# A change to a kernel

A Trainium2 kernel in raw Bass. Each change is traced through the code before it is run; then its result is given, and at the end why.

## The inputs

From the reference program:

~~~python
kernel_name = 'mk_adaln_attn_ffn_d1_seqx_r4_e9f8de'
~~~

The reference program's inputs, by name, type and shape:

~~~text
x: float32 [4, 512, 512]
cond_2048: float32 [4, 512]
L0_cond_coupling: float32 [512, 512]
L0_cond_bias: float32 [512]
L0_attn_Wqkv_w: float32 [1536, 512]
L0_attn_Wqkv_b: float32 [1536]
L0_cond2_ada_w: float32 [512, 3072]
L0_cond2_ada_b: float32 [3072]
L0_cond2_qkv_w: float32 [512, 6144]
L0_cond2_qkv_b: float32 [6144]
L0_cond2_out_w: float32 [2048, 512]
L0_cond2_out_b: float32 [512]
L0_cond2_ffn_w1: float32 [512, 2048]
L0_cond2_ffn_b1: float32 [2048]
L0_cond2_ffn_w2: float32 [2048, 512]
L0_cond2_ffn_b2: float32 [512]
L0_ffn_up_weight: float32 [2048, 512]
L0_ffn_down_weight: float32 [512, 2048]
L0_ffn_up_scale: float32 [2048]
L0_ffn_down_scale: float32 [512]
L0_ffn_output_scale: float32 [1]
~~~

## The kernel

This version passes the check below. Parts that the changes do not touch are left out, as marked.

~~~python
from contextlib import ExitStack
import numpy as np
import concourse.bass as bass
from concourse import mybir
F32 = mybir.dt.float32
F32R = mybir.dt.float32r
F16 = mybir.dt.float16
BF16 = mybir.dt.bfloat16
ALU = mybir.AluOpType
ACT = mybir.ActivationFunctionType
AX = mybir.AxisListType
P = 128
B, T, D = 4, 512, 512
C = D // P
TOK = B * T
TT = T // P
# ... lines 17 to 23 left out
SCALE = 8192.0
# ... lines 25 to 28 left out
    def __init__(self, sem, start=0):
        self.sem, self.now = sem, start
# ... lines 31 to 35 left out
TURN_AT, CHUNK, GROUPS_FROM, GROUPS0 = 8, 64, 4, 12
CHUNKS = T // CHUNK
H0, DH0 = 16, 32
STATE_SCALE, TURN_SCALE = 64.0, 256.0
PRODUCTS = ((0, 0), (0, 1), (1, 0))
KEY_SCALE = float(1.0 / np.sqrt(D // 16))
def scan_phase(nc, io, x_dram, u_dram, swapped_dram, v_dram, held):
    sems = []
    with ExitStack() as ctx:
        def sb(n, s, d): return ctx.enter_context(nc.sbuf_tensor(n, s, d))
        def ps(n): return ctx.enter_context(nc.psum_tensor(n, [P, 512], F32))
        def sem(n):
            sems.append(nc.alloc_semaphore(n))
            return sems[-1]
        xT = sb("xT", [P, C, B, T], F32)
        drive = sb("drive", [P, C, B, T], F32)
# ... lines 52 to 60 left out
        bias_s = sb("bias_s", [P, C], F32)
# ... lines 62 to 70 left out
        net = sb("net", [P, C, B], F32)
        cub = sb("cub", [P, C, B], F32)
        slope = sb("slope", [P, C, B], F32)
        known = sb("known", [P, STAGES, C, B], F32)
        twice = sb("twice", [P, C, B], F32)
        thirds = sb("thirds", [P, STAGES - 1, C, B], F32)
        mix = sb("mix", [P, C, B, 3], F32)
        gq = sb("gq", [P, 2, C, B], F32)
        gp = sb("gp", [P, 4, C, B], F32)
        drive_now = sb("drive_now", [P, C, B], F32)
        factors = sb("factors", [P, 5, C, B], F32)
        p_sum = sb("p_sum", [P, C, B], F32)
        banks = [ps(f"bank{i}") for i in range(4)]
        ada_bank, fill_bank = ps("ada_bank"), ps("fill_bank")
        turn_bank = [fill_bank, ps("turn_bank")]
        wq = wT[:, :, :, :].rearrange("p i c d -> p (i c d)").bitcast(F16).rearrange("p (a c n) -> p a c n", a=2, c=C)
        less_identity = sb("less_identity", [P, P], F16)
        states = sb("states", [P, 2, 2, C, B, CHUNK], F16)
        state = sb("state", [P, 2, C, B], F32)
        u_out = sb("u_out", [P, 2 * C, B * CHUNK], F32)
        v_out = sb("v_out", [P, 2, H0, DH0 + 1], F32)
        qk_bias = sb("qk_bias", [P, 2 * C], F32)
        ada = held["ada"]
        ada_bias = sb("ada_bias", [P, ADA], F32)
# ... lines 95 to 100 stand in the diff
        s_th = sem("s_th")
        s_tf = sem("s_tf")
        s_tl = sem("s_tl")
        s_mm = sem("s_mm")
        s_rate = sem("s_rate")
        s_net, s_third, s_psum, s_p = sem("s_net"), sem("s_third"), sem("s_psum"), sem("s_p")
        s_dve, s_pool = sem("s_dve"), sem("s_pool")
        s_now, s_factors, s_v_ones = sem("s_now"), sem("s_factors"), sem("s_v_ones")
        s_kept = sem("s_kept")
        s_table = sem("s_table")
        s_x_out, s_ada_bias, s_ada, s_ada_done = sem("s_x_out"), sem("s_ada_bias"), sem("s_ada"), sem("s_ada_done")
        s_ada_w = [sem(f"s_ada_w{i}") for i in range(ADA_SLOTS)]
        s_wq = [sem(f"s_wq{i}") for i in range(4)]
        s_qk_bias, s_key, s_turned, s_free, s_whi, s_rest = [sem("s_" + n) for n in ("qk_bias", "key", "turned", "free", "whi", "rest")]
        s_split, s_group, s_u, s_less, s_held = [sem("s_" + n) for n in ("split", "group", "u_out", "less", "held")]
        block = ctx.enter_context(nc.Block())
        x_tiles = io["x"].rearrange("b (i r p) d -> (b i) p r d", p=P, r=2)
        PAIRS = B * TT // 2
        WT = 3 * D // P
        UNSCALE = 1.0 / (STATE_SCALE * TURN_SCALE)
        FREE_TURNS = 2 * WT
        STORES = 9 * C + 4
        def chunk_of(t):
            c, at = t // CHUNK, t % CHUNK - GROUPS_FROM
            return c, at // 4 if c >= 1 and 0 <= at < 4 * GROUPS0 else None, at % 4
        def store_swapped(queue, c, g, parts):
            of = u_out[:, 2 * g:2 * g + 2, :].rearrange("p e (b t) -> p (e b) t", b=B)
            for i in parts:
                to = 16 * (i ^ 1)
                queue.dma_start(swapped_dram[to:to + 16, 2 * g * B:(2 * g + 2) * B, c * CHUNK:(c + 1) * CHUNK],
                                of[16 * i:16 * i + 16]).then_inc(s_u, 16)
        @block.sync
        def _(sp):
            sp.dma_start(coup[:, :, :], io["L0_cond_coupling"].rearrange("(c p) k -> p c k", p=P)).then_inc(s_coup, 16)
            for j in range(PAIRS):
# ... lines 136 to 142 stand in the diff
                if m >= 4:
                    sp.wait_ge(s_turned, m - 3)
                sp.dma_start(rows[:, m % 4, :], w_tiles[m]).then_inc(s_wq[m % 4], 16)
            sp.wait_ge(s_tr, C + 2 * PAIRS)
            for m in range(4):
                load_weights(m)
            with nc.allow_non_contiguous_dma(reason="bias values, once"):
                sp.dma_start(qk_bias[:, :], io["L0_attn_Wqkv_b"][0:2 * D].rearrange("(m p) -> p m", p=P)).then_inc(s_qk_bias, 16)
                sp.dma_start(ada_bias[:, :], io["L0_cond2_ada_b"].rearrange("(m p) -> p m", p=P)).then_inc(s_ada_bias, 16)
            ada_w_view = io["L0_cond2_ada_w"].rearrange("(c p) n -> p c n", p=P)
            def load_ada(e):
                if e >= ADA_SLOTS:
# ... lines 155 to 161 stand in the diff
                load_weights(m)
            for e in range(ADA_SLOTS, ADA // ADA_PER):
                load_ada(e)
            def store_qk(c, g):
                of = u_out[:, 2 * g:2 * g + 2, :].rearrange("p e (b t) -> p (e b) t", b=B)
                sp.dma_start(u_dram[:, 2 * g * B:(2 * g + 2) * B, c * CHUNK:(c + 1) * CHUNK], of).then_inc(s_u, 16)
            sp.wait_ge(s_v_ones, 1)
            def store_v(c, pair):
                for b in range(2):
                    sp.dma_start(v_dram[2 * pair + b, c * CHUNK:(c + 1) * CHUNK, :], v_out[CHUNK * b:CHUNK * b + CHUNK, pair].rearrange("p h n -> p (h n)")).then_inc(s_u, 16)
            for c in range(CHUNKS - 1):
                sp.wait_ge(s_free, FREE_TURNS + GROUPS0 * (c + 1))
                for g in range(C):
                    store_qk(c, g)
                    store_swapped(sp, c, g, range(8))
                for pair in range(2):
                    store_v(c, pair)
                if c == 0:
                    sp.wait_ge(s_ada_done, ADA)
                    sp.dma_start(held["bias_rows"][0:48, :], io["L0_cond2_qkv_b"].rearrange("(m p) -> m p", p=P)).then_inc(s_held, 16)
                    sp.dma_start(held["bias_rows"][48:52, :], io["L0_cond2_out_b"].rearrange("(m p) -> m p", p=P)).then_inc(s_held, 16)
                    sp.dma_start(held["bias_rows"][52:56, :], io["L0_cond2_ffn_b2"].rearrange("(m p) -> m p", p=P)).then_inc(s_held, 16)
                    qkv_w = io["L0_cond2_qkv_w"].rearrange("(c p) n -> p c n", p=P)
                    for x in range(2):
                        sp.dma_start(held["raw_qk"][:, x], qkv_w[:, :, x * INNER:x * INNER + DH1]).then_inc(s_held, 16)
                    sp.dma_start(held["raw_vo"], qkv_w[:, :, 2 * INNER:2 * INNER + 512]).then_inc(s_held, 16)
                    with nc.allow_non_contiguous_dma(reason="2048 bias values, once"):
# ... lines 189 to 192 left out
                    sp.dma_start(held["sin"], io["const_sin"]).then_inc(s_held, 16)
                    sp.dma_start(held["x"], x_dram[:, :, 0, :]).then_inc(s_held, 16)
                    with nc.allow_non_contiguous_dma(reason="512 bias values, once"):
                        sp.dma_start(held["v_bias"], io["L0_attn_Wqkv_b"][2 * D:3 * D].rearrange("(m p) -> p m", p=P)).then_inc(s_held, 16)
            done = FREE_TURNS + GROUPS0 * (CHUNKS - 1)
            for g in range(C):
                sp.wait_ge(s_free, done + 2 * g + 2)
                store_qk(CHUNKS - 1, g)
                store_swapped(sp, CHUNKS - 1, g, range(4))
            for pair in range(2):
                sp.wait_ge(s_free, done + 2 * C + 2 * pair + 2)
                store_v(CHUNKS - 1, pair)
            sp.wait_ge(s_held, 16 * 13)
            sp.wait_ge(s_u, 16 * STORES * CHUNKS)
        @block.scalar
        def _(act):
            act.dma_start(identity[:, :], io["const_identity"]).then_inc(s_small, 16)
            act.dma_start(cond_rows[:, :], io["cond_2048"]).then_inc(s_small, 16)
            with nc.allow_non_contiguous_dma(reason="512 bias values, once"):
                act.dma_start(bias_c[:, :], io["L0_cond_bias"].rearrange("(c p) -> p c", p=P)).then_inc(s_small, 16)
            act.wait_ge(s_small, 48)
            act.activation(less_identity[:, :], identity[:, :], ACT.Copy, scale=-1.0 / TURN_SCALE).then_inc(s_less, 1)
            act.wait_ge(s_pre, 1)
            act.activation(scratch[:, 4:8], scratch[:, 0:4], ACT.Tanh).then_inc(s_table, 1)
# ... lines 217 to 227 stand in the diff
                    act.wait_ge(s_group, GROUPS0 * (c - 1))
                act.wait_ge(s_clip, t + 1)
                act.activation(states[:, c % 2, 0, :, :, at], q[:, :, :], ACT.Copy, scale=STATE_SCALE / SCALE)
                if t >= 3:
                    act.wait_ge(s_split, t - 2)
                act.activation(state[:, t % 2], q[:, :, :], ACT.Copy, scale=STATE_SCALE / SCALE).then_inc(s_kept, 1)
            def one_step(t, behind=None):
                for s in range(STAGES):
                    u = s % 2
                    for half, at in enumerate(HALVES):
                        act.wait_ge(s_q, t * 2 * STAGES + (2 * s + half + 1))
                        act.activation(tanh_parts[:, u, at, :, 0], ys[:, s, at, :, 2], ACT.Tanh, scale=1.0 / SCALE).then_inc(s_th, 1)
                        act.activation(tanh_full[:, u, at], ys[:, s, at, :, 2], ACT.Tanh, scale=1.0 / SCALE).then_inc(s_tf, 1)
                    if s == 0 and t >= 1:
                        keep(t)
                    if behind is not None:
                        behind(s)
            def ada_block(m):
                act.activation(ada[:, m, :], ada_bank[:, m * B:(m + 1) * B], ACT.Identity, bias=ada_bias[:, m:m + 1]).then_inc(s_ada_done, 1)
            def turned_part(m, half, part):
                if part == 0:
                    act.wait_ge(s_turned, m + 1)
                else:
                    act.wait_ge(s_rest, m + 1)
                of = turn_bank[m % 2][:, half * 2 * P:(half + 1) * 2 * P].rearrange("p (c n) -> p c n", c=2)
                act.activation(wq[:, part, 2 * half:2 * half + 2, m * P:(m + 1) * P], of, ACT.Copy,
                               scale=TURN_SCALE).then_inc(s_whi if part == 0 else s_free, 1)
            def take_qk(m, bank):
                act.activation(u_out[:, m % C * 2 + m // C, :], bank[:, 0:B * CHUNK], ACT.Identity, bias=qk_bias[:, m:m + 1],
                               scale=UNSCALE if m < C else UNSCALE * KEY_SCALE).then_inc(s_free, 1)
            def take_v(pair, n, bank):
                heads = slice(n * H0 // 2, (n + 1) * H0 // 2)
                act.activation(v_out[:, pair, heads, 0:DH0], bank[:, 0:2 * P].rearrange("p (h n) -> p h n", n=DH0), ACT.Copy,
                               scale=UNSCALE).then_inc(s_free, 1)
            def take(c, g):
                act.wait_ge(s_group, GROUPS0 * (c - 1) + g + 1)
                if g == 0 and c >= 2:
                    act.wait_ge(s_u, 16 * STORES * (c - 1))
                if g < 2 * C:
                    take_qk(g, fill_bank)
                else:
                    take_v((g - 2 * C) // 2, g % 2, fill_bank)
            act.wait_ge(s_w, 2)
            for t in range(T):
                m, part = (t - TURN_AT - 1) // 2, (t - TURN_AT - 1) % 2
                first = (t - ADA_AT - ADA) * 2
# ... lines 274 to 280 stand in the diff
                else:
                    one_step(t)
                if t == TURN_AT + 2 * WT + 1:
                    act.wait_ge(s_qk_bias, 16)
                    act.activation(qk_bias[:, C:2 * C], qk_bias[:, C:2 * C], ACT.Copy, scale=KEY_SCALE).then_inc(s_key, 1)
                    act.wait_ge(s_key, 1)
                c, g, at = chunk_of(t)
                if g is not None and at == 3:
                    take(c, g)
            keep(T)
            done = GROUPS0 * (CHUNKS - 1)
            act.wait_ge(s_u, 16 * STORES * (CHUNKS - 1))
            for j in range(GROUPS0):
                act.wait_ge(s_group, done + j + 1)
                if j < 2 * C:
                    take_qk(j // 2 + j % 2 * C, banks[j % 4])
                else:
                    take_v((j - 2 * C) // 2, j % 2, banks[j % 4])
                if j % 2 == 1 and 0 <= j // 2 - 1 < C:
                    act.wait_ge(s_free, FREE_TURNS + done + j - 1)
                    store_swapped(act, CHUNKS - 1, j // 2 - 1, range(4, 8))
        @block.tensor
        def _(pe):
            pe.wait_ge(s_small, 48)
            pe.wait_ge(s_coup, 16)
            for k in range(C):
                for m in range(C):
                    last = pe.matmul(banks[k][:, m * P:(m + 1) * P], coup[:, m, k * P:(k + 1) * P], identity[:, :],
                                     is_transpose=True, start=(m == 0), stop=(m == C - 1), skip_group_check=True)
                last.then_inc(s_tr, 1)
# ... lines 311 to 322 stand in the diff
            last.then_inc(s_tr, 1)
            pe.wait_ge(s_w, 3)
            pe.wait_ge(s_ones, 1)
            def ada_part(m, k):
                e = m // ADA_PER
                if m % ADA_PER == 0 and k == 0:
                    pe.wait_ge(s_ada_w[e % ADA_SLOTS], 16 * (e // ADA_SLOTS + 1))
                at = m % ADA_PER * P
                last = pe.matmul(ada_bank[:, m * B:(m + 1) * B], ada_w[e % ADA_SLOTS][:, k, at:at + P], condT[:, k, :],
                                 start=(m == 0 and k == 0), stop=(m == ADA - 1 and k == C - 1), skip_group_check=True)
                if k == C - 1:
                    last.then_inc(s_ada, 1)
            def turn(m, c):
                if c == 0:
                    pe.wait_ge(s_wq[m % 4], 16 * (m // 4 + 1))
                    if m >= 2:
                        pe.wait_ge(s_free, 2 * (m - 1))
                last = pe.matmul(turn_bank[m % 2][:, c * P:(c + 1) * P], rows[:, m % 4, c * P:(c + 1) * P], identity[:, :],
                                 start=(c == 0), stop=False, skip_group_check=True)
                if c == C - 1:
                    last.then_inc(s_turned, 1)
            def less_high(m):
                pe.wait_ge(s_whi, 2 * m + 2)
                pe.matmul(turn_bank[m % 2][:, :].rearrange("p (c n) -> p c n", c=C), less_identity[:, :], wq[:, 0, :, m * P:(m + 1) * P],
                          start=False, stop=True, skip_group_check=True).then_inc(s_rest, 1)
            def qk_product(c, x, bank, m):
                k, (a, b) = x // 3, PRODUCTS[x % 3]
                return pe.matmul(bank[:, 0:B * CHUNK], wq[:, a, k, m], states[:, c % 2, b, k].rearrange("p b t -> p (b t)"),
# ... lines 351 to 365 left out
            def one_step(t, behind=None):
                for s in range(STAGES):
                    u, w_of = s % 2, WEIGHTS_OF[s]
                    out = banks[2 * u:2 * u + 2]
                    def low_blocks(outputs, inputs):
                        for m in outputs:
                            sums = out[m // 2][:, (m % 2) * 3 * B:(m % 2 + 1) * 3 * B].rearrange("p (b n) -> p b n", n=3)
                            for k in inputs:
                                pe.matmul(sums[:, :, 2], w_lo[:, w_of, k, m * P:(m + 1) * P], tanh_parts[:, u, k, :, 0],
                                          start=(m % 2 == 0 and k == 0), stop=False, skip_group_check=True)
                    def high_blocks(outputs, inputs):
                        for m in outputs:
                            sums = out[m // 2][:, (m % 2) * 3 * B:(m % 2 + 1) * 3 * B].rearrange("p (b n) -> p b n", n=3)
                            for k in inputs:
                                last = pe.matmul(sums[:, :, 1:3], w_hi[:, w_of, k, m * P:(m + 1) * P], tanh_parts[:, u, k],
                                                 start=False, stop=(m % 2 == 1 and k == C - 1), skip_group_check=True)
                        return last
                    pe.wait_ge(s_th, t * 2 * STAGES + (2 * s + 1))
                    low_blocks((0, 1, 2, 3), (0, 1))
                    pe.wait_ge(s_th, t * 2 * STAGES + (2 * s + 2))
                    low_blocks((0, 1, 2, 3), (2, 3))
                    pe.wait_ge(s_tl, t * 2 * STAGES + (2 * s + 1))
                    high_blocks((0, 1), (0, 1))
                    pe.wait_ge(s_tl, t * 2 * STAGES + (2 * s + 2))
                    high_blocks((0, 1), (2, 3)).then_inc(s_mm, 1)
                    high_blocks((2, 3), (0, 1, 2, 3)).then_inc(s_mm, 1)
                    if behind is not None:
                        behind(s)
            def plain(first, count):
                with pe.Fori(0, count // PE_UNROLL) as steps:
                    for i in range(PE_UNROLL):
                        one_step(steps * PE_UNROLL + (i + first))
            plain(0, TURN_AT)
            for t in range(TURN_AT, ADA_AT):
                m, odd = (t - TURN_AT) // 2, (t - TURN_AT) % 2
                if odd:
                    one_step(t, lambda s: less_high(m) if s == STAGES - 1 else None)
                else:
                    one_step(t, lambda s: turn(m, s))
            for m in range(ADA):
                one_step(ADA_AT + m, lambda s: ada_part(m, s))
            plain(ADA_AT + ADA, CHUNK - ADA_AT - ADA)
            pe.wait_ge(s_free, FREE_TURNS)
            for c in range(1, CHUNKS):
                at, free = c * CHUNK, FREE_TURNS + GROUPS0 * (c - 1)
                plain(at, GROUPS_FROM)
                at += GROUPS_FROM
                pe.wait_ge(s_split, c * CHUNK)
                with pe.Fori(0, 2 * C) as m:
                    for i in range(4):
                        one_step(m * 4 + (at + i), behind(i, lambda x: qk_product(c - 1, x, fill_bank, bass.ds(m * P, P)), m + free))
                at, free = at + 8 * C, free + 2 * C
                for pair in range(2):
                    with pe.Fori(0, 2) as n:
                        for i in range(4):
                            one_step(n * 4 + (at + i),
                                     behind(i, lambda x: v_product(c - 1, x, fill_bank, pair, bass.ds(n * (2 * P) + 2 * D, 2 * P)), n + free))
                    at, free = at + 8, free + 2
                plain(at, (c + 1) * CHUNK - at)
            pe.wait_ge(s_q, T * 2 * STAGES + 2)
            for j in range(GROUPS0):
                if j >= 4:
                    pe.wait_ge(s_free, FREE_TURNS + GROUPS0 * (CHUNKS - 1) + j - 3)
                if j == 0:
                    pe.wait_ge(s_split, T)
                for x in range(12):
                    if j < 2 * C:
                        m = j // 2 + j % 2 * C
                        last = qk_product(CHUNKS - 1, x, banks[j % 4], slice(m * P, (m + 1) * P))
                    else:
                        at = 2 * D + j % 2 * 2 * P
                        last = v_product(CHUNKS - 1, x, banks[j % 4], (j - 2 * C) // 2, slice(at, at + 2 * P))
                last.then_inc(s_group, 1)
        @block.vector
        def _(v):
            v.memset(scratch[:, 0:4], 0.0).then_inc(s_pre, 1)
            v.wait_ge(s_small, 48)
            v.tensor_scalar(bias_s[:, :], bias_c[:, :], SHIFT_P, SCALE, ALU.subtract, ALU.mult).then_inc(s_bias, 1)
            for k in range(C):
                v.wait_ge(s_tr, k + 1)
                for i, gain in enumerate((H, 2 * H, H / 3)):
                    v.tensor_scalar(wT[:, i, k, :], banks[k][:, :], gain * SCALE, None, ALU.mult).then_inc(s_ev, 1)
            v.wait_ge(s_ev, 3 * C)
# ... lines 449 to 458 stand in the diff
            v.wait_ge(s_w, 3)
            v.memset(mix[:, :, :, 0], 0.0)
            v.memset(mix[:, :, :, 2], 1.0)
            v.tensor_scalar(p[:, :, :], condT[:, :, :], SHIFT_P, SCALE, ALU.subtract, ALU.mult).then_inc(s_p, 1)
            for i in range(4):
                last = v.memset(banks[i][:, 0:C // 2 * B * 3], 1.0)
            last.then_inc(s_ones, 1)
            v.tensor_scalar(ys[:, 0, :, :, 2], condT[:, :, :], SCALE, None, ALU.mult).then_inc(s_q, 2)
            v.wait_ge(s_q, 2)
            v.wait_ge(s_ones, 1)
            n = 0
            marks = {}
            def own(name, ins):
                nonlocal n
                ins.then_inc(s_dve, 1)
                n += 1
                marks[name] = n
            def after(name):
                if name in marks:
                    v.wait_ge(s_dve, marks[name])
            def stt(out, in0, scalar, in1, op0=ALU.mult, op1=ALU.add):
                return v.scalar_tensor_tensor(out=out, in0=in0, scalar=scalar, in1=in1, op0=op0, op1=op1)
            def low_part(t, s, half):
                u, at = s % 2, HALVES[half]
                v.wait_ge(s_tf, t * 2 * STAGES + (2 * s + half + 1))
                v.tensor_tensor(tanh_parts[:, u, at, :, 1], tanh_full[:, u, at], tanh_parts[:, u, at, :, 0],
                                ALU.subtract).then_inc(s_tl, 1)
            def result(t, s, between=None):
                u, to = s % 2, (s + 1) % STAGES
                for half, at in enumerate(HALVES):
                    v.wait_ge(s_mm, t * 2 * STAGES + (2 * s + half + 1))
                    if half == 0 and s != 2:
                        after("base")
                    v.tensor_tensor_scan(ys[:, to, at].rearrange("p c b n -> p (c b n)"), mix[:, at].rearrange("p c b n -> p (c b n)"),
                                         banks[2 * u + half][:, 0:C // 2 * B * 3], 0.0, ALU.mult, ALU.add).then_inc(s_q, 1)
                    if half == 0 and between is not None:
                        between()
            def cubed(y, gain=1.0):
                own("cub", stt(cub[:, :, :], y, -gain / (3.0 * SCALE * SCALE), y, ALU.mult, ALU.mult))
# ... lines 498 to 503 left out
            def stage_0(t):
                v.wait_ge(s_q, t * 2 * STAGES + 2)
                v.tensor_scalar(q[:, :, :], ys[:, 0, :, :, 2], -CLAMP * SCALE, CLAMP * SCALE, ALU.max, ALU.min).then_inc(s_clip, 1)
# ... lines 507 to 555 left out
            def stage_3(t):
# ... lines 557 to 560 left out
                low_part(t, 3, 1)
                sloped(y3, THIRD + GAIN[3])
                v.wait_ge(s_psum, t + 1)
                own("moved", stt(p_new[:, :, :], rate[:, 3], EPSILON * H / 3, p_sum[:, :, :]))
                after("slope")
                own("base", v.tensor_tensor(mix[:, :, :, 1], slope[:, :, :], known[:, 3], ALU.add))
                after("moved")
                v.tensor_scalar(p[:, :, :], p_new[:, :, :], (-CLAMP - SHIFT_P) * SCALE, (CLAMP - SHIFT_P) * SCALE,
                                ALU.max, ALU.min).then_inc(s_p, 1)
                result(t, 3)
            for t in range(T):
                stage_0(t)
                stage_1(t)
                stage_2(t)
                stage_3(t)
            v.wait_ge(s_q, T * 2 * STAGES + 2)
            v.tensor_scalar(q[:, :, :], ys[:, 0, :, :, 2], -CLAMP * SCALE, CLAMP * SCALE, ALU.max, ALU.min).then_inc(s_clip, 1)
        @block.gpsimd
        def _(g):
            f = EPSILON * H / 3
            values = [1 - 4 * THIRD, H / 3, f, 2 * f]
            by_rest, by_third_h, by_f, by_two_f = [factors[:, i] for i in range(len(values))]
            for i, value in enumerate(values):
                last = g.memset(factors[:, i], value)
# ... lines 585 to 591 stand in the diff
            def own(ins):
                nonlocal n
                ins.then_inc(s_pool, 1)
                n += 1
                return n
            def after(mark):
                g.wait_ge(s_pool, mark)
            def state_low(t, of, c, at):
                g.wait_ge(s_kept, t)
                high, low = [states[:, c % 2, part, :, :, bass.ds(at, 1)].rearrange("p c b o -> p c (b o)") for part in (0, 1)]
                tt(low, state[:, of], high, ALU.subtract).then_inc(s_split, 1)
            def one_step(t, low=None):
                g.tensor_copy(drive_now[:, :, :], drive[:, :, :, bass.ds(t, 1)].rearrange("p c b o -> p c (b o)")).then_inc(s_now, 1)
                g.wait_ge(s_now, t + 1)
                g.wait_ge(s_p, t + 1)
                tt(net[:, :, :], drive_now[:, :, :], p[:, :, :], ALU.subtract).then_inc(s_net, 1)
                g.wait_ge(s_clip, t + 1)
                g.wait_ge(s_rate, t * 3 + 1)
                own(tt(gq[:, 0], q[:, :, :], by_rest, ALU.mult))
                g.wait_ge(s_net, t + 1)
                of_net = own(tt(gq[:, 1], net[:, :, :], by_third_h, ALU.mult))
                if low is not None:
                    state_low(t, *low)
                after(of_net)
                tt(thirds[:, 0], gq[:, 0], gq[:, 1], ALU.add).then_inc(s_third, 1)
                g.wait_ge(s_rate, t * 3 + 2)
                own(tt(gp[:, 0], rate[:, 0], by_f, ALU.mult))
                g.wait_ge(s_rate, t * 3 + 3)
                both = own(tt(gp[:, 1], rate[:, 1], rate[:, 2], ALU.add))
                after(both)
                both = own(tt(gp[:, 2], gp[:, 1], by_two_f, ALU.mult))
                after(both)
                both = own(tt(gp[:, 3], gp[:, 2], gp[:, 0], ALU.add))
                after(both)
                tt(p_sum[:, :, :], gp[:, 3], p[:, :, :], ALU.add).then_inc(s_psum, 1)
            def settle():
                nonlocal n
                g.sem_clear(s_pool)
# ... lines 630 to 635 stand in the diff
                with g.Fori(0, CHUNK // UNROLL - 1) as steps:
                    settle()
                    for i in range(UNROLL):
                        one_step(steps * UNROLL + (c * CHUNK + UNROLL + i), (i % 2, c, steps * UNROLL + (UNROLL + i - 1)))
            state_low(T, T % 2, CHUNKS - 1, CHUNK - 1)
    nc.clear_and_free_semaphores(sems)
    nc.all_engine_barrier()
PARTS = (0, 1)
def product(pe, out, weight, activation, chunks):
    n = 0
    for k in range(chunks):
        for a, b in PRODUCTS:
            last = pe.matmul(out, weight(a, k), activation(b, k), start=(n == 0), stop=(n == 3 * chunks - 1))
            n += 1
    return last
M0 = D // P
NEG_INF = -10000.0
ROUND_TILES = ((0, 1), (2,), (3,))
ROUND_BLOCKS = [[(i, j) for i in tiles for j in range(i + 1)] for tiles in ROUND_TILES]
ROUNDS = B * M0 * 3
class Tile:
    def __init__(self, n):
        self.n, self.row, self.g, self.of_k = n, n // (2 * M0), n // 2 % M0, n % 2 == 1
        self.m = M0 + self.g if self.of_k else self.g
# ... lines 660 to 671 left out
def causal_phase(nc, io, x_dram, u_dram, swapped_dram, v_dram, xa_dram, held):
    sems = []
    with ExitStack() as ctx:
        def sb(n, s, d=F32): return ctx.enter_context(nc.sbuf_tensor(n, s, d))
        def sem(n):
            sems.append(nc.alloc_semaphore(n))
            return sems[-1]
        def ps(n): return ctx.enter_context(nc.psum_tensor(n, [P, 512], F32))
# ... lines 680 to 688 left out
        val = sb("val", [P, 2, TT, H0, DH0 + 1])
# ... lines 690 to 695 left out
        tokens = sb("o_tokens", [P, TT, D])
# ... lines 697 to 794 left out
        def _(pe):
# ... lines 796 to 836 left out
            def turn_back(row, c):
# ... lines 838 to 841 left out
                for i in range(TT):
                    last = pe.matmul(turn_bank[use % 2][:, i * P:(i + 1) * P], tokens[:, i, c * P:(c + 1) * P], identity[:, :],
                                     is_transpose=True, start=(i == 0), stop=(i == TT - 1), skip_group_check=True)
# ... lines 845 to 862 left out
        def _(act):
            def rotated_high(t):
# ... lines 865 to 867 left out
                act.activation(qk[0][:, t.m, :], turned[:, :], ACT.Copy).then_inc(s_rhi, 1)
            def exps(k, j):
# ... lines 870 to 872 left out
                for n, (at, wide) in enumerate(pieces(k)):
                    last = act.activation(probs[:, k % 2, j, at:at + wide], score_bank[j][:, at:at + wide], ACT.Exp, bias=shift[:, j, n:n + 1])
                last.then_inc(s_exped, 1)
            def copied(k, j):
# ... lines 877 to 879 left out
                act.activation(pt[:, k % 2, j, 0:width(k)], turn_bank[use_of[k, j] % 2][:, 0:width(k)], ACT.Copy).then_inc(s_freed_act, 1)
# ... lines 881 to 954 left out
TILES_V = TT
# ... lines 956 to 959 left out
class Plan:
    def __init__(self):
# ... lines 962 to 965 left out
        for u in range(HEADS):
# ... lines 967 to 973 left out
            elif g >= 1:
# ... lines 975 to 988 left out
        last = len(self.norms) - 1
# ... lines 990 to 1003 left out
def attention_phase(nc, io, xa_dram, n1_dram, n2_dram, base_dram, held):
    sems = []
    plan = Plan()
    with ExitStack() as ctx:
        def sb(n, s, d=F32): return ctx.enter_context(nc.sbuf_tensor("t_" + n, s, d))
        def ps(n): return ctx.enter_context(nc.psum_tensor("t_" + n, [P, 512], F32))
        def sem(n):
            sems.append(nc.alloc_semaphore("t_" + n))
            return sems[-1]
        score_bank, turn_bank = [ps(f"scores{i}") for i in range(2)], [ps(f"turned{i}") for i in range(2)]
        out_bank, bank = ps("out"), [ps(f"bank{i}") for i in range(3)]
# ... lines 1015 to 1017 left out
        bias = sb("bias", [P, 56])
# ... lines 1019 to 1024 left out
        val = [sb(f"v{p}", [P, 2, TT, GROUP * DH1], F32R) for p in PARTS]
        att = [sb(f"a{p}", [P, 2, GROUP, T], F32R) for p in PARTS]
        pt = [sb(f"pt{p}", [P, TT, TT, P], F32R) for p in PARTS]
        peak, shift, sums, inverse = [sb(n, [P, TT]) for n in ("peak", "shift", "sums", "inverse")]
# ... lines 1029 to 1031 left out
        s_bturn, s_bias, s_own = sem("bturn"), sem("bias"), sem("own")
# ... lines 1033 to 1153 left out
        def _(pe):
            def free(unit):
# ... lines 1156 to 1160 left out
                elif before.kind == "mean":
                    pe.wait_ge(s_cent, C * before.a + C)
                elif before.kind == "var":
# ... lines 1164 to 1174 left out
            def project(unit):
# ... lines 1176 to 1189 left out
                elif unit.kind == "v":
# ... lines 1191 to 1209 left out
            def scores(u, i):
# ... lines 1211 to 1214 left out
                elif i == 0:
# ... lines 1216 to 1219 left out
            def turn(u, i):
# ... lines 1221 to 1223 left out
                for j in range(TT):
                    last = pe.matmul(turn_bank[i % 2][:, j * P:(j + 1) * P], probs[:, i, j * P:(j + 1) * P], identity[:, :], is_transpose=True,
                                     start=(j == 0), stop=(j == TT - 1), skip_group_check=True)
                last.then_inc(s_turned, 1)
            def values(u):
# ... lines 1229 to 1232 left out
                if h == 0:
                    pe.wait_ge(s_ulo, plan.place["v", group, TT - 1].i + 1)
                n = 0
                for j in range(TT):
                    for a, b in PRODUCTS:
                        last = pe.matmul(out_bank[:, :], val[a][:, group % 2, j, h * DH1:(h + 1) * DH1], pt[b][:, :, j, :],
                                         start=(n == 0), stop=(n == 3 * TT - 1))
# ... lines 1240 to 1266 left out
            for i in range(TT):
# ... lines 1268 to 1272 left out
        def _(act):
            def weights_high(h):
                for x in range(2):
# ... lines 1276 to 1278 left out
                    act.activation(w_qk[0][:, x], raw_qk[:, x], ACT.Copy).then_inc(s_qkhi, 1)
            def weights_vo_high(w):
# ... lines 1281 to 1284 left out
                act.activation(w_vo[0][:, :, :], raw_vo[:, :, :], ACT.Copy).then_inc(s_vohi, 1)
            def take(unit):
                act.wait_ge(s_proj, unit.n + 1)
                of = bank[unit.n % 3]
                if unit.kind == "v":
                    if unit.a >= 2:
                        act.wait_ge(s_valued, GROUP * (unit.a - 1))
                    act.activation(val[0][:, unit.a % 2, unit.b, :], of[:, :], ACT.Copy).then_inc(s_uhi, 1)
# ... lines 1293 to 1296 left out
                act.activation((q_p, k_p)[x][0][:, :], of[:, :], ACT.Identity, bias=bias[:, x * H1 + unit.a % H1:x * H1 + unit.a % H1 + 1]).then_inc(s_uhi, 1)
            def high(u, i):
# ... lines 1299 to 1301 left out
                act.activation(pt[0][:, i], turn_bank[i % 2][:, :].rearrange("p (j t) -> p j t", j=TT), ACT.Copy).then_inc(s_high, 1)
            def exp(u, i):
# ... lines 1304 to 1306 left out
                act.activation(probs[:, i, :], score_bank[i % 2][:, :], ACT.Exp, bias=shift[:, i:i + 1], scale=SCORE_SCALE,
                               accum_out=sums[:, i:i + 1]).then_inc(s_exped, 1)
            def att_high(u):
# ... lines 1310 to 1313 left out
                act.activation(att[0][:, group % 2, h, :], out_bank[:, :], ACT.Identity,
                               bias=bias[:, 2 * H1 + u % H1:2 * H1 + u % H1 + 1]).then_inc(s_ahi, 1)
            def norm_high(j, c):
# ... lines 1317 to 1319 left out
                elif kind == 2:
# ... lines 1321 to 1323 left out
                act.activation(parts[0][:, c, :], norm_source(j)[:, c, :], ACT.Copy).then_inc(s_nxhi, 1)
# ... lines 1325 to 1327 left out
            def norm_square_high(j, c):
                act.wait_ge(s_nsq, C * j + c + 1)
                act.wait_ge(s_cent, C * j + C)
                act.activation(parts[0][:, c, :], src[:, c, :], ACT.Copy).then_inc(s_nqhi, 1)
# ... lines 1332 to 1334 left out
            def norm_out_high(j, c):
# ... lines 1336 to 1338 left out
                act.activation(norm_out(j)[0][:, c, :], centred[:, c, :], ACT.Identity, bias=ada[:, at, row:row + 1]).then_inc(s_nohi, 1)
            def norm_base(j, c):
# ... lines 1341 to 1343 left out
                act.activation(carried[row % 2][:, c, :], carried[row % 2][:, c, :], ACT.Identity, bias=gated[:, 1, c, row:row + 1]).then_inc(s_ncar, 1)
            def start_row(row):
                act.wait_ge(s_car[row % 2], 16 * (row // 2 + 1))
                for c in range(C):
                    act.activation(carried[row % 2][:, c, :], carried[row % 2][:, c, :], ACT.Identity, bias=gated[:, 0, c, row:row + 1]).then_inc(s_start, 1)
# ... lines 1349 to 1407 left out
            for i in range(TT):
# ... lines 1409 to 1421 left out
        def _(v):
# ... lines 1423 to 1428 left out
            def take(unit):
# ... lines 1430 to 1447 left out
                v.scalar_tensor_tensor(out=lo, in0=of[:, :], scalar=bias[:, at:at + 1], in1=hi.bitcast(F32), op0=ALU.add,
# ... lines 1449 to 1456 left out
            def low(u, i):
                v.wait_ge(s_high, 4 * u + i + 1)
                v.tensor_tensor(pt[1][:, i], turn_bank[i % 2][:, :].rearrange("p (j t) -> p j t", j=TT), pt[0][:, i].bitcast(F32),
# ... lines 1460 to 1466 left out
            def att_low(u):
                group, h = u // GROUP, u % GROUP
                v.wait_ge(s_ahi, u + 1)
                v.scalar_tensor_tensor(out=att[1][:, group % 2, h, :], in0=out_bank[:, :], scalar=bias[:, 2 * H1 + u % H1:2 * H1 + u % H1 + 1],
# ... lines 1471 to 1513 left out
            v.tensor_copy(bias[:, :], score_bank[0][:, 0:56]).then_inc(s_bias, 1)
            v.wait_ge(s_bias, 1)
            for kind in (1, 2):
                at = SCALES[kind]
                v.tensor_scalar(one_plus[:, kind - 1], ada[:, at:at + C, :], 1.0, None, ALU.add)
                for b in range(B):
                    last = v.tensor_tensor(gated[:, kind - 1, :, b], ada[:, GATES[kind]:GATES[kind] + C, b], bias[:, 48 + C * (kind - 1):48 + C * kind], ALU.mult)
# ... lines 1521 to 1573 left out
            for i in range(TT):
# ... lines 1575 to 1599 left out
def ffn_phase(nc, io, sign, parts_dram, base_dram, result, held=None):
    with ExitStack() as ctx:
        tag = "b_" if sign else "g_"
        def sb(n, s, d=F32): return ctx.enter_context(nc.sbuf_tensor(tag + n, s, d))
        def sem(n): return ctx.enter_context(nc.semaphore(tag + n))
# ... lines 1605 to 1628 left out
        if sign:
# ... lines 1630 to 1632 left out
            tokens = sb("tokens", [P, TT, D])
            down_scale, output_scale = sb("down_scale", [P, C]), sb("output_scale", [P, 1])
            s_ident, s_tr = sem("ident"), sem("tr")
# ... lines 1636 to 1657 left out
        def _(sp):
            def load(n):
                if n >= RAW:
                    if sign:
                        sp.wait_ge(s_tr, 4 * (n - RAW + 1))
# ... lines 1663 to 1687 left out
            for b in range(B):
# ... lines 1689 to 1696 left out
                if sign:
                    for i in range(TT):
                        sp.wait_ge(s_tok, b * TT + i + 1)
                        sp.dma_start(result[b, i * P:(i + 1) * P, :], tokens[:, i, :]).then_inc(s_out, 16)
            if sign:
                sp.wait_ge(s_out, 16 * B * TT)
# ... lines 1703 to 1710 left out
        def _(pe):
            def turn(q):
# ... lines 1713 to 1720 left out
                last.then_inc(s_tr, 1)
            def turn_back(b, i):
                if i == 0:
                    pe.wait_ge(s_done, C * (b + 1))
                if b * TT + i >= 2:
                    pe.wait_ge(s_tok, b * TT + i - 1)
# ... lines 1727 to 1730 left out
            def hidden(g):
                b, j = g // HT, g % HT
                if j == 0:
                    if sign:
                        pe.wait_ge(s_xlo, b + 1)
                    elif b >= 1:
# ... lines 1737 to 1751 left out
            def output(g):
# ... lines 1753 to 1761 left out
                for m in range(C):
# ... lines 1763 to 1767 left out
                    elif m == C - 1:
# ... lines 1769 to 1774 left out
            for g in range(B * HT):
# ... lines 1776 to 1780 left out
                if sign and g >= HT and TOKENS_AT <= g % HT < TOKENS_AT + TT:
                    turn_back(g // HT - 1, g % HT - TOKENS_AT)
                output(g)
            if sign:
                for i in range(TT):
# ... lines 1786 to 1789 left out
        def _(act):
            def ready(n):
                act.wait_ge(s_raw[n % RAW], raw_count(n))
                act.activation(part(0, n), raw[n % RAW], ACT.Copy).then_inc(s_whi, 1)
            def sign_of(q):
                n, r = q // 4, q % 4
                i = n // 2
                act.wait_ge(s_tr, q + 1)
                to = w1[0][:, r, 512 * i:512 * (i + 1)] if n % 2 == 0 else w2[0][:, 4 * i + r, :]
                act.activation(to, tb[q % 2][:, :], ACT.Sign).then_inc(s_whi, 1)
            def x_high(b):
# ... lines 1801 to 1803 left out
                act.activation(x_p[0][b % 2], x32[:, b % 2], ACT.Copy).then_inc(s_xhi, 1)
# ... lines 1805 to 1815 left out
            for g in range(B * HT):
# ... lines 1817 to 1820 left out
                if sign:
                    act.activation(h[g % 2], hb[g % 2][:, :], ACT.Relu, scale=per_hidden[:, j:j + 1]).then_inc(s_act, 1)
                else:
                    act.activation(h[g % 2], hb[g % 2][:, :], ACT.Gelu, bias=per_hidden[:, j:j + 1]).then_inc(s_act, 1)
# ... lines 1825 to 1830 left out
                act.activation(h_p[0][:, g % 2, :], h[g % 2], ACT.Copy).then_inc(s_hhi, 1)
                if b == 0:
# ... lines 1833 to 1835 left out
                    elif FIRST_LOADS + j < LOADS:
# ... lines 1837 to 1840 left out
        def _(v):
# ... lines 1842 to 1850 left out
            def finish(b):
                if sign or b >= 1:
                    v.wait_ge(s_base, 16 * (b + (1 if sign else 0)))
                for m in range(C):
                    v.wait_ge(s_acc, C * b + m + 1)
                    if sign and b >= 1 and m == 0:
                        v.wait_ge(s_tt, TT * b)
                    v.scalar_tensor_tensor(out=(final if sign else base)[:, m, :], in0=acc[m][:, :], scalar=gate[:, m, ROWS[b]:ROWS[b] + 1],
                                           in1=base[:, m, :], op0=ALU.mult, op1=ALU.add).then_inc(s_done, 1)
            def take_tokens(b, i):
                v.wait_ge(s_tt, b * TT + i + 1)
                if b >= 1:
                    v.wait_ge(s_out, 16 * ((b - 1) * TT + TT))
# ... lines 1864 to 1874 left out
            for g in range(B * HT):
# ... lines 1876 to 1883 left out
                if sign and b >= 1 and TOKENS_AT <= j < TOKENS_AT + TT:
                    take_tokens(b - 1, j - TOKENS_AT)
            finish(B - 1)
            if sign:
                for i in range(TT):
# ... lines 1889 to 1903 left out
def program(nc, io, out):
# ... lines 1905 to 1913 left out
    with ExitStack() as outer:
# ... lines 1915 to 1921 left out
        later.update(tensors(outer, [("probs", [P, TT, T], F32), ("carried1", [P, C, T], F32)]))
# ... lines 1923 to 1939 left out
~~~

## The check

Each version is built for the chip and then run in the instruction-level simulator with its race detector on. The run must end, and the outputs must be finite and agree with the reference within bounds. A version can fail by a data race, a semaphore race, a deadlock, NaN or inf, wrong values, a read of memory that it has not written, or a refusal by the build. The simulator fills memory that was never written with NaN and refuses most reads of bytes that still belong to an earlier tile.

## Change 1, to the kernel above

~~~diff
--- before.py
+++ after.py
@@ -95,6 +95,7 @@
         ada_w = [xT[:, i, 0:ADA_PER, :].rearrange("p b t -> p (b t)").rearrange("p (k n) -> p k n", k=C) for i in range(ADA_SLOTS)]
         s_rows = [sem(f"s_rows{i}") for i in range(2)]
         s_coup, s_small, s_tr, s_ev, s_w, s_pre = [sem("s_" + n) for n in ("coup", "small", "tr", "ev", "w", "pre")]
+        s_xev = sem("s_xev")
         s_bias, s_drive, s_ones = sem("s_bias"), sem("s_drive"), sem("s_ones")
         s_q = sem("s_q")
         s_clip = sem("s_clip")
@@ -136,7 +137,7 @@
                 if j >= 2:
                     sp.wait_ge(s_tr, C + 2 * (j - 1))
                 sp.dma_start(rows[:, 2 * (j % 2):2 * (j % 2) + 2, :], x_tiles[j]).then_inc(s_rows[j % 2], 16)
-            sp.wait_ge(s_ev, 3 * C + 2 * PAIRS)
+            sp.wait_ge(s_xev, 2 * PAIRS)
             sp.dma_start(x_dram, xT[:, :, :, :]).then_inc(s_x_out, 16)
             w_tiles = io["L0_attn_Wqkv_w"].rearrange("(m p) k -> m p k", p=P)
             def load_weights(m):
@@ -155,7 +156,7 @@
                     sp.wait_ge(s_ada, (e - ADA_SLOTS + 1) * ADA_PER)
                 sp.dma_start(ada_w[e % ADA_SLOTS], ada_w_view[:, :, e * ADA_PER * P:(e + 1) * ADA_PER * P]).then_inc(s_ada_w[e % ADA_SLOTS], 16)
             sp.wait_ge(s_x_out, 16)
-            sp.wait_ge(s_drive, 2 * PAIRS)
+            sp.wait_ge(s_drive, B + B * C)
             for e in range(ADA_SLOTS):
                 load_ada(e)
             for m in range(4, WT):
@@ -217,11 +218,18 @@
             act.wait_ge(s_bias, 1)
             for j in range(2 * PAIRS):
                 b, i = j // TT, j % TT
-                act.wait_ge(s_ev, 3 * C + j + 1)
-                for c in range(C):
-                    last = act.activation(drive[:, c, b, i * P:(i + 1) * P], xT[:, c, b, i * P:(i + 1) * P], ACT.Identity,
-                                          bias=bias_s[:, c:c + 1], scale=SCALE)
-                last.then_inc(s_drive, 1)
+                act.wait_ge(s_tr, C + j + 1)
+                act.activation(xT[:, :, b, i * P:(i + 1) * P], banks[j % 4][:, :].rearrange("p (c t) -> p c t", c=C), ACT.Copy).then_inc(s_xev, 1)
+                if i == 1:
+                    act.wait_ge(s_xev, j)
+                    for c in range(C):
+                        last = act.activation(drive[:, c, b, 0:P], xT[:, c, b, 0:P], ACT.Identity, bias=bias_s[:, c:c + 1], scale=SCALE)
+                    last.then_inc(s_drive, 1)
+            def driven(n):
+                b, c = n // C, n % C
+                if n == 0:
+                    act.wait_ge(s_xev, 2 * PAIRS)
+                act.activation(drive[:, c, b, P:T], xT[:, c, b, P:T], ACT.Identity, bias=bias_s[:, c:c + 1], scale=SCALE).then_inc(s_drive, 1)
             def keep(t):
                 c, at = (t - 1) // CHUNK, (t - 1) % CHUNK
                 if at == 0 and c >= 2:
@@ -274,7 +282,9 @@
                 if t == ADA_AT + ADA:
                     act.wait_ge(s_ada_bias, 16)
                     act.wait_ge(s_ada, ADA)
-                if 0 <= m < WT:
+                if t < TURN_AT:
+                    one_step(t, lambda s: driven(2 * t + s - 1) if s in (1, 2) else None)
+                elif 0 <= m < WT:
                     one_step(t, lambda s: turned_part(m, s - 1, part) if s in (1, 2) else None)
                 elif 0 <= first < ADA:
                     one_step(t, lambda s: ada_block(first + s - 1) if s in (1, 2) else None)
@@ -311,12 +321,15 @@
             for j in range(2 * PAIRS):
                 if j % 2 == 0:
                     pe.wait_ge(s_rows[(j // 2) % 2], 16 * (j // 4 + 1))
-                pe.wait_ge(s_ev, 3 * (j + 1) if j < C else 2 * C + j + 1)
+                if j < C:
+                    pe.wait_ge(s_ev, 3 * (j + 1))
+                else:
+                    pe.wait_ge(s_xev, j - 3)
                 for c in range(C):
                     last = pe.matmul(banks[j % 4][:, c * P:(c + 1) * P], rows[:, j % 4, c * P:(c + 1) * P], identity[:, :],
                                      is_transpose=True, start=(c == 0), stop=(c == C - 1), skip_group_check=True)
                 last.then_inc(s_tr, 1)
-            pe.wait_ge(s_ev, 2 * C + 2 * PAIRS + 1)
+            pe.wait_ge(s_xev, 2 * PAIRS - 3)
             for c in range(C):
                 last = pe.matmul(banks[0][:, c * B:(c + 1) * B], cond_rows[:, c * P:(c + 1) * P], identity[0:B, 0:B],
                                  start=(c == 0), stop=(c == C - 1), skip_group_check=True)
@@ -449,10 +462,6 @@
             v.tensor_copy(w_hi[:, :, :, :], wT[:, :, :, :]).then_inc(s_w, 1)
             v.wait_ge(s_w, 1)
             v.tensor_tensor(w_lo[:, :, :, :], wT[:, :, :, :], w_hi[:, :, :, :], ALU.subtract).then_inc(s_w, 1)
-            for j in range(2 * PAIRS):
-                b, i = j // TT, j % TT
-                v.wait_ge(s_tr, C + j + 1)
-                v.tensor_copy(xT[:, :, b, i * P:(i + 1) * P], banks[j % 4][:, :].rearrange("p (c t) -> p c t", c=C)).then_inc(s_ev, 1)
             v.wait_ge(s_tr, C + 2 * PAIRS + 1)
             condv = banks[0][:, 0:C * B].rearrange("p (c b) -> p c b", c=C)
             v.tensor_copy(condT[:, :, :], condv).then_inc(s_w, 1)
@@ -585,7 +594,7 @@
             last.then_inc(s_factors, 1)
             g.memset(v_out[:, :, :, DH0], 1.0).then_inc(s_v_ones, 1)
             g.wait_ge(s_factors, 1)
-            g.wait_ge(s_drive, 2 * PAIRS)
+            g.wait_ge(s_drive, B)
             n = 0
             def tt(out, a, b, op):
                 return g.tensor_tensor(out, a, b, op)
@@ -630,6 +639,8 @@
                 n = 0
             for c in range(CHUNKS):
                 settle()
+                if c * CHUNK == P:
+                    g.wait_ge(s_drive, B + B * C)
                 for i in range(UNROLL):
                     t = c * CHUNK + i
                     one_step(t, (t % 2, (t - 1) // CHUNK, (t - 1) % CHUNK) if t >= 1 else None)
~~~

### Trace

**Step 1. The diff, hunk by hunk.**
- Hunk 1 allocates semaphore `s_xev`.
- Hunk 2: the sync queue's store of `xT` to `x_dram` now waits `s_xev >= 2 * PAIRS` (16) in place of `s_ev >= 28`.
- Hunk 3: the sync wait before `load_ada` goes from `s_drive >= 16` to `B + B * C` = 20. `ada_w` aliases `xT`.
- Hunk 4: ScalarE now evacuates `banks[j % 4]` into `xT`, computes `drive[..., 0:P]` at `i == 1`, and gets `driven(n)` for `drive[..., P:T]`.
- Hunk 5: ScalarE steps `t < TURN_AT` run `driven` behind stages 1 and 2.
- Hunk 6: the TensorE waits for bank reuse move to `s_xev` (tiles `j >= 4`, and the condition matmul).
- Hunk 7: VectorE loses its evacuation loop, with its waits on `s_tr` and its 16 increments of `s_ev`.
- Hunk 8: GpSimd starts at `s_drive >= B` (4).
- Hunk 9: GpSimd waits `s_drive >= 20` when `c * CHUNK == P`.

**Step 2. Counts.** B = C = TT = 4, PAIRS = 8, so there are 16 tiles. `s_xev` ends at 16. `i == 1` holds at j = 1, 5, 9, 13, which gives four `s_drive` increments. `driven(2 * t + s - 1)` with s in (1, 2) and t = 0..7 gives n = 0..15, one increment each. The total is 20, as hunks 3 and 9 ask. Hunk 9 fires at c = 2, before `one_step(128)`.

**Step 3. ScalarE's own dependence.** Does `drive[:, c, b, 0:P]` read landed bytes? At j = 1, `act.wait_ge(s_xev, j)` asks for 1, which tile 0 supplies. At j = 13 it asks for 13, tiles 0..12, and tile 12 is the one read (b = 3, i = 0). The ScalarE queue is strict FIFO per the Trainium skill's PSUM page, and all `s_xev` increments come from it. `driven(0)` waits for 16, after which every slice of `xT` is landed. `bias_s` is covered by `act.wait_ge(s_bias, 1)`. ScalarE may read PSUM and write SBUF, so the operands are legal, and the view `[p, c, t]` of 4 x 128 matches the destination.

**Step 4. TensorE reusing banks.** Tile 4 goes to bank 0 and waits `s_xev >= 1`, tile 0 gone. Tile 9, bank 1, waits for 6, tiles 0..5, and tile 5 was its predecessor. Tile 15, bank 3, waits for 12, tile 11 gone. For j < 4, `s_ev >= 3 * (j + 1)` still covers the coupling evacuation on VectorE. The condition matmul writes `banks[0]` and waits `s_xev >= 2 * PAIRS - 3` = 13, so tile 12 has been read. This wait says nothing about tiles 13, 14 and 15 in banks 1, 2 and 3, which the matmul itself does not touch.

**Step 5. Deadlock from the interleaving?** ScalarE at j needs `s_tr >= 5 + j`. TensorE at j needs tile j - 4 evacuated and the rows loaded. Sync reloads `rows` on `s_tr >= C + 2 * (j - 1)`, which TensorE supplies. No cycle there. Sync then waits `s_drive >= 20`, reached at ScalarE's t = 7. Steps 0..7 need `s_tr`, `s_w`, `s_ones`, `s_p` and GpSimd, whose gate is now 4, so nothing in them waits for sync's later loads. `turn(0, ...)` at t = 8 needs `s_wq[0]`, loaded before that wait. No cycle shows.

**Step 6. `drive` and `xT` reuse.** GpSimd reads `drive[:, :, :, t]` for t < 128 while `driven` writes columns 128..511: disjoint addresses. For t >= 128 the wait for 20 precedes. The `ada_w` loads into `xT` follow both `s_x_out >= 16` and `s_drive >= 20`, so the store and the last ScalarE reads are done.

**Step 7. What went with the removed VectorE block.** Formerly VectorE read all four banks itself before its later bank writes. What remains on that queue is:
`v.wait_ge(s_tr, C + 2 * PAIRS + 1)`, the copy of `condv` into `condT`, `v.wait_ge(s_w, 3)`, two memsets of `mix`, the `p` operation, then
`for i in range(4): last = v.memset(banks[i][:, 0:C // 2 * B * 3], 1.0)`.
The question is whether anything orders these memsets after ScalarE's reads of tiles 13, 14 and 15.

The wait asks for `s_tr >= 21`, the increment of the condition matmul. That matmul follows `s_xev >= 13`. So the chain into VectorE carries tiles 0..12 only. `s_w >= 3` is VectorE's own count. No printed VectorE line between the wait and the memsets names `s_xev`, `s_drive` or `s_th`.

**Step 8. The schedule by hand.** ScalarE finishes tile 12 and `s_xev` becomes 13. TensorE may issue its four small condition matmuls once tiles 13..15 are transposed into banks 1..3, which needs only `s_xev` of 10, 11 and 12. `s_tr` reaches 21. Meanwhile ScalarE at j = 13 copies `banks[1]` (512 columns), then waits `s_xev >= 13`, then runs four activations on `drive`, and only then reads `banks[2]` for j = 14 and `banks[3]` for j = 15. VectorE, if its weight splitting is already over, does small operations and sets columns 0..23 of banks 1, 2 and 3 to 1.0.

Bank 0 is safe, since tile 12 was read. Banks 1, 2 and 3 each have a ScalarE read and a VectorE write with no path between them, in the same bytes. The PSUM page adds that two engines on one bank and quadrant at once collide. If VectorE goes first, `xT` for tiles 14 and 15 takes ones in part of its chunk 0, wrong finite values; if the weight splitting delays it, the values happen to be right. The missing order is there either way.

**Step 9. Could a later wait save it?** TensorE's first step into the banks waits on `s_ones` and on `s_th`, and ScalarE raises `s_th` after its tile loop, so TensorE's writes are ordered behind ScalarE's reads. That wait stands on TensorE, after the memsets, and does nothing for VectorE.

**Step 10. Remaining semaphores.** `s_ev` now ends at 12, and its remaining printed waits ask for at most 12. `s_xev` and `s_drive` have one incrementing engine each. `s_xev` comes from the `sem` helper, so it is in the list cleared at the end.

**Step 11. Weighing.** The counts, bank reuse by TensorE, and the `drive` split hold. The one fault is VectorE's memset of `banks[1]`, `banks[2]` and `banks[3]`, which no wait places behind ScalarE's reads of tiles 13..15. Wrong values depend on timing, while the absent order holds on every schedule. The forecast is that the race detector reports an unordered PSUM read and write between ScalarE and VectorE.

Verdict before the run: it fails with a data race (chance of passing: 4 in 100).

### Result

The version failed with a data race.

~~~text
PsumBankConflict: PSUM bank conflict (core 0): DVE WRITE(bank1) and the earlier Activation READ(bank1) both use PSUM bank 1, partitions 0-31, and nothing orders them: the earlier instruction is Activation instruction #31 and engine DVE is only synchronized with Activation instructions through #30.
Prior Instruction I-492 : ACT Activation wait:S[s_tr]>=18 out=[dt.float32@xT_set+1664:[[8192, 128], [2048, 4], [1, 128]]] in=[dt.float32@bank1_set:[[512, 128], [1, 512]], 0, 1, 0] func=ActivationFunctionType.Copy  update:S[s_xev]++1
Current Instruction I-43561 : DVE Memset out=[dt.float32@bank1_set:[[512, 128], [1, 24]]] mode=Const constant=1065353216 
~~~

## Trying a fix

Steps 7 and 8 found it. Activation #31 waits `s_tr` >= 18 and writes `xT_set+1664`, so it is tile 13; the DVE Memset of 24 columns hits its `bank1`. VectorE needs `s_xev >= 2 * PAIRS` before its bank memsets, covering tiles 13 to 15.

~~~diff
--- before.py
+++ after.py
@@ -470,4 +470,5 @@
             v.memset(mix[:, :, :, 2], 1.0)
             v.tensor_scalar(p[:, :, :], condT[:, :, :], SHIFT_P, SCALE, ALU.subtract, ALU.mult).then_inc(s_p, 1)
+            v.wait_ge(s_xev, 2 * PAIRS)
             for i in range(4):
                 last = v.memset(banks[i][:, 0:C // 2 * B * 3], 1.0)
~~~

All 16 increments of `s_xev` ride on the ScalarE bank copies, so the wait orders every such read before the memsets, and TensorE follows through `s_ones`. ScalarE's tile loop needs only earlier VectorE work, so no deadlock cycle appears. The other hand-overs of `xT`, `drive` and the banks counted out correctly. The remaining risk is a second fault in left-out lines or in the split of `drive`, which the early stop hid. Chance of passing: 90 in 100.

The patched version passed the check.

The run confirms that with VectorE's wait for all 16 `s_xev` increments no conflict is reported; the patched version was not run on a chip. The patch cures the fault and keeps the change whole. It gives up an overlap: the memset of `banks[0]` now also waits for tiles 13 to 15. By the code, raising TensorE's wait `2 * PAIRS - 3` to `2 * PAIRS` would also give the order, but would hold back the condition matmul; that version was not run.

## Why change 1 failed

The deciding rule, from the Trainium skill's PSUM page, is that accesses by two engines to one bank and quadrant must be ordered by a semaphore, by bank and not by address. Before the change VectorE evacuated these banks itself, earlier on its own strict FIFO queue, and its `v.wait_ge(s_w, 3)`, for the later copy of `condv` into `condT`, covered those reads before the memsets. A run on a chip can go wrong: a memset that lands before the read puts ones into `xT`, and an overlapping access raises `PSUM_COLLISION`. Which of these would happen on a chip was not tested.

The trace in hindsight. Steps 7 and 8 decided it, and the forecast named the fault that the run reported. The report names one pair; the pairs in banks 2 and 3 rest on the code. With one added wait the patched version passes, so the simulator reports nothing further about the counts, the bank reuse by TensorE or the split of `drive`. Step 2's count of `driven` rests on printed lines, apart from the left-out value `STAGES`, of which it needs only that stages 1 and 2 exist.

To carry over. When PSUM evacuation moves to another engine, check each later access to those banks by the old engine, and by any engine that was ordered through it. Its waits, directly or through other engines, must cover the last evacuating read of each bank that it touches. A wait on a matmul carries only the reads which TensorE had waited for by that matmul.
